# A change to a kernel

A Trainium2 kernel in raw Bass. Each change is traced through the code before it is run; then its result is given, and at the end why.

## The inputs

The reference program's inputs, by name, type and shape:

~~~text
x: float32 [1250, 768]
src: int32 [40000]
dst: int32 [40000]
edge_type_3: int32 [40000]
node_type_3: int32 [1250]
L0_gnn_node_emb: float32 [3, 128]
L0_gnn_w_rel1: float32 [3, 896, 896]
L0_gnn_w_root1: float32 [896, 896]
L0_gnn_b1: float32 [896]
L0_gnn_w_rel2: float32 [3, 896, 768]
L0_gnn_w_root2: float32 [896, 768]
L0_gnn_b2: float32 [768]
L0_gnn_w_rel3: float32 [3, 768, 768]
L0_gnn_w_root3: float32 [768, 768]
L0_gnn_b3: float32 [768]
L0_ffn_router_w: float32 [768, 8]
L0_ffn_wi: float32 [8, 768, 384]
L0_ffn_wo: float32 [8, 384, 768]
L1_gnn_W: float32 [768, 768]
L1_gnn_b: float32 [768]
L1_ffn_norm1_w: float32 [768]
L1_ffn_norm1_b: float32 [768]
L1_ffn_qkv_w: float32 [2304, 768]
L1_ffn_qkv_b: float32 [2304]
L1_ffn_proj_w: float32 [768, 768]
L1_ffn_proj_b: float32 [768]
L1_ffn_norm2_w: float32 [768]
L1_ffn_norm2_b: float32 [768]
L1_ffn_w_gate: float32 [768, 8]
L1_ffn_W1: float32 [8, 768, 384]
L1_ffn_b1: float32 [8, 384]
L1_ffn_W2: float32 [8, 384, 768]
L1_ffn_b2: float32 [8, 768]
~~~

## The kernel

This version passes the check below. Parts that the changes do not touch are left out, as marked.

~~~python
from contextlib import ExitStack
import concourse.bass as bass
from concourse import mybir
F32, F16 = mybir.dt.float32, mybir.dt.float16
I32, U32, U16 = mybir.dt.int32, mybir.dt.uint32, mybir.dt.uint16
ALU = mybir.AluOpType
ACT = mybir.ActivationFunctionType
AX_X = mybir.AxisListType.X
N = 1250
TP = 125
NT = N // TP
D = 768
KD = D // 128
NREL = 3
EP = 125
NBUCKET = NREL * NT
EXPERTS = 8
HID = 384
KH = HID // 128
# ... lines 20 to 24 left out
TYPE_ROWS = 35
NODE_COLS = ((0, 418), (418, 416), (834, 416))
BANKS3 = ((0, 512), (512, 512), (1024, 226))
PICKS = {"m0": 1, "m1": 2}
SLOT_TILES = {tag: (n * N + 127 * EXPERTS) // 128 for tag, n in PICKS.items()}
TABLE_COLS = {tag: n + 1 for tag, n in SLOT_TILES.items()}
SUM_COLS = ((0, 4), (4, 3), (7, 3))
SUM_BANKS = ((4, 5, 6), (7, 0, 1))
SPREAD = ((0, 112), (112, TP))
PARTS = 16 * len(SPREAD)
HALF = N // 2
# ... lines 36 to 41 left out
def build(nc, a, out):
    E = a["src"].shape[0]
    EJ = E // EP
# ... lines 45 to 47 left out
    with ctx:
        sems = {}
        def sem(name):
            if name not in sems:
                sems[name] = ctx.enter_context(nc.semaphore(name))
            return sems[name]
        def sb(name, shape, dt=F32, scope=ctx):
            return scope.enter_context(nc.sbuf_tensor(name, shape, dt))
        ident = sb("ident", [128, 128])
# ... lines 57 to 61 left out
        rstd = sb("rstd", [128, NT])
# ... lines 63 to 70 stand in the diff
        ones_col = sb("ones_col", [128, 2], F16)
        eye8 = sb("eye8", [128, EXPERTS])
# ... lines 73 to 75 left out
        top_idx_f = sb("top_idx_f", [128, NT, 8])
        logit = sb("logit", [128, NT, EXPERTS])
        row_max = sb("row_max", [128, 2, NT], F16)
        soft = sb("soft", [128, NT, EXPERTS])
        share = sb("share", [128, 4, NT])
# ... lines 81 to 91 left out
        mt = ExitStack()
# ... lines 93 to 100 left out
        chosen16 = sb("chosen16", [128, NT, EXPERTS], F16, mt)
        expert_slot = sb("expert_slot", [128, NT, EXPERTS], F32, mt)
# ... lines 103 to 117 stand in the diff
        mt.close()
        hT_hi = sb("hT_hi", [128, 7, N], F16)
        hT_lo = sb("hT_lo", [128, 7, N], F16)
        hT_hi_flat, hT_lo_flat = (t[:, :, :].rearrange("p k n -> p (k n)") for t in (hT_hi, hT_lo))
        acc = sb("acc", [128, NT, 896])
# ... lines 123 to 129 left out
        onehot.close()
        y = ExitStack()
# ... lines 132 to 138 stand in the diff
        src1 = sb("src1", [128, EJ], F32, edge)
        perm_tile = sb("perm_tile", [128, PERM_RING, ETILES + 1], F16, edge)
# ... lines 141 to 143 left out
        early_rows = [[sb(f"early_{q}{r}", [128, NT, 448], F16, early) for q in ("hi", "lo")] for r in range(NREL - 1)]
# ... lines 145 to 147 left out
        early_rows.append([sb(f"early_{q}2", [128, NT, 448], F16, early) for q in ("hi", "lo")])
# ... lines 149 to 155 left out
        kind = sb("kind", [128, EJ], F32, edge)
# ... lines 157 to 171 left out
        lane_i = sb("lane_i", [128, EJ], I32, edge)
        tile_i = sb("tile_i", [128, EJ], I32, edge)
# ... lines 174 to 180 stand in the diff
        stage = sb("stage", [128, 2, D], F32, e0)
# ... lines 182 to 188 stand in the diff
        packed_rows = sb("packed_rows", [128, 3, 2, D], F16, e1)
# ... lines 190 to 197 stand in the diff
        gcn_stage = sb("gcn_stage", [128, 2, D], F32, e2)
        e2.close()
# ... lines 200 to 222 left out
        ot_hi = sb("ot_hi", [128, N], F16, at)
# ... lines 224 to 235 stand in the diff
            pieces.append((src, k, cols, done, value))
# ... lines 237 to 258 left out
        def w_of(g):
            _, k, cols, _, _ = pieces[g]
# ... lines 261 to 264 left out
        def row(reg3, i, lo, hi, parts=TP):
            return reg3[:parts, bass.ds(i, 1), lo:hi].rearrange("p o n -> p (o n)")
        def cols(t2, start, n, parts=128):
            return t2[:parts, bass.ds(start, n)]
        def spread(eng, dst, src, name):
            for lo, hi in SPREAD:
                eng.dma_start(dst(lo, hi), src(lo, hi)).then_inc(sem(name), 16)
# ... lines 272 to 274 left out
        def node_view(v):
            v = v.rearrange("(t p) d -> p t d", p=TP)
            return lambda lo, hi: v[lo:hi]
# ... lines 278 to 324 left out
        def nth(tag):
            return {"m0": 1, "m1": 2}[tag]
# ... lines 327 to 333 left out
        def _(sp):
# ... lines 335 to 348 left out
            def load_experts(tag, split, region, value):
                w1, w2 = expert_weights[tag]
                for x in range(EXPERTS):
                    if x:
                        sp.wait_ge(sem("w1_split"), 3 * (block_of(tag) + x))
                    else:
                        sp.wait_ge(sem("w_split"), split)
                    sp.dma_start(wraw[:, 0:KD * HID].rearrange("p (k n) -> p k n", k=KD),
                                 w1[x].rearrange("(k p) n -> p k n", p=128)).then_inc(sem("w1_in"), 16)
                    if x == 0:
                        for m in range(NT):
                            sp.wait_ge(sem("pack_low"), NT * nth(tag) - NT + m + 1)
# ... lines 361 to 363 left out
                        sp.wait_ge(sem(region), value)
                    else:
# ... lines 366 to 381 stand in the diff
            load_experts("m1", len(pieces), "pr_free", 4 + 2 * NT * 6)
        @block.gpsimd
        def _(pool):
            pool.iota(pidx[:, 0:1], [[0, 1]], base=0, channel_multiplier=1,
                      allow_small_or_imprecise_dtypes=True).then_inc(sem("iota_ready"), 1)
            pool.iota(iota_n[:, :], [[1, N]], base=0, channel_multiplier=0,
# ... lines 388 to 400 stand in the diff
            def split_to(last):
                while split[0] <= min(last, len(pieces) - 1):
# ... lines 403 to 412 left out
                    pool.tensor_tensor(lo, raw, hi, ALU.subtract).then_inc(sem("w_split"), 1)
# ... lines 414 to 422 left out
            for m in range(NT):
                pool.wait_ge(sem("variance"), 1 + powers("n1") + m)
# ... lines 425 to 437 stand in the diff
                pool.nop().then_inc(sem(f"{tag}_out_free"), 2)
# ... lines 439 to 448 left out
                for t in range(SLOT_TILES[tag]):
                    if t + 2 < TABLE_COLS[tag]:
                        gather(t + 2)
                    if t:
                        pool.wait_ge(sem(f"{tag}_scattered"), 16 * t)
                        pool.nop().then_inc(sem(f"{tag}_out_free"), 1)
# ... lines 455 to 457 left out
                    if tag == "m0":
                        pool.indirect_dma_start(moe_dram[tag][:, :], rows_of_tile, out_ring[:, t % 2, :], None
# ... lines 460 to 466 stand in the diff
            move_rows("m0")
# ... lines 468 to 479 left out
            split_to(proj_pieces[0])
# ... lines 481 to 486 stand in the diff
            act.dma_start(qk_bias[:, :], a["qk_b"]).then_inc(sem("consts_in"), 16)
            act.dma_start(b1_cols[:, :], a["b1x"]).then_inc(sem("consts_in"), 16)
            act.dma_start(router32[:, :, :], a["router"].rearrange("(k p) n -> p k n", p=128)).then_inc(sem("consts_in"), 16)
            act.dma_start(root_raw[:, :], a["root1"][D:896, :]).then_inc(sem("types_in"), 16)
# ... lines 491 to 501 stand in the diff
                    act.wait_ge(sem("t_full"), turned_before(tag) + job + 1)
# ... lines 503 to 505 left out
            def transposed(tag, K, func, pack=None, staged_rows=None, also=lambda m: None):
                for m in range(NT):
                    if pack:
                        act.wait_ge(sem("staged"), staged_before(tag) + m + 1)
                        if m >= 3:
                            act.wait_ge(sem(f"{pack}_rows_out{m % 3}"), PARTS * (m // 3))
# ... lines 512 to 590 left out
            def adjacency(first, last):
                with act.Fori(first, last) as bq:
                    for q in range(4):
                        act.wait_ge(sem("adj_full"), 4 * bq + q + 1)
                        act.activation(row(adj, 2 * bq + q // 2, HALF * (q % 2), HALF * (q % 2 + 1)),
                                       ps[:TP, 2 * q:2 * q + 2, :].rearrange("p a b -> p (a b)")[:, :HALF],
                                       ACT.Copy).then_inc(sem("adj_free"), 1)
            adjacency(0, 9)
# ... lines 599 to 604 stand in the diff
                transposed(f"t{L}", LAYERS[L][0], ACT.Relu)
                relational(L)
            def split_high(tag, x, parts):
                for i in parts:
# ... lines 609 to 613 left out
                    act.activation(hi[:, x % 2, c], raw[:, c], ACT.Copy).then_inc(sem(f"{name}_high"), 1)
            def tokens_high(tag, t):
                act.wait_ge(sem(f"{tag}_turned"), t + 1)
                act.activation(gt_hi[:, :, :].rearrange("p k n -> p (k n)"),
# ... lines 618 to 626 stand in the diff
                    for hc in range(KH):
                        act.wait_ge(sem(f"{tag}_h_full"), KH * t + hc + 1)
                        p = ps[:, 6 + hc % 2, 0:128]
                        if tag == "m0":
                            act.activation(ht_hi[:, hc, :], p, ACT.Relu).then_inc(sem("m0_h_high"), 1)
                        else:
                            b = b1_cols[:, x * KH + hc:x * KH + hc + 1]
                            act.activation(gelu32[:, hc, :], p, ACT.Gelu, bias=b)
                            act.activation(ht_hi[:, hc, :], p, ACT.Gelu, bias=b).then_inc(sem("m1_h_high"), 1)
                        if hc < 2:
                            nxt(hc)
                    tokens_high(tag, t + 1)
                    nxt(2)
                    act.wait_ge(sem(f"{tag}_o_full"), 2 * t + 1)
                    act.wait_ge(sem(f"{tag}_out_free"), t + 1)
                    act.activation(row(out_ring, t % 2, 0, 384, 128), ps[:, 4, 0:384], ACT.Copy,
                                   scale=slot_gate[:, bass.ds(t, 1)]).then_inc(sem(f"{tag}_o_left"), 1)
                    nxt(3, 4, 5)
                for x in range(EXPERTS):
                    lo = act.value_load(expert_start_i[0:1, x:x + 1], min_val=0, max_val=SLOT_TILES[tag])
                    hi = act.value_load(expert_start_i[0:1, x + 1:x + 2], min_val=1, max_val=SLOT_TILES[tag])
                    with act.Fori(lo, lo + 1) as t:
                        if x + 1 < EXPERTS:
                            tile(x, t, lambda *parts: split_high(tag, x + 1, parts))
                        else:
                            tile(x, t)
                    with act.If(lo + 1 < hi):
                        with act.Fori(lo + 1, hi) as t:
                            tile(x, t)
                act.wait_ge(sem(f"{tag}_o_left"), hi + 1)
                act.nop().then_inc(sem(f"{tag}_o_left"), SLOT_TILES[tag])
                act.wait_ge(sem(f"{tag}_scattered"), 16 * SLOT_TILES[tag])
                for h in range(2 if tag == "m0" else 0):
                    spread(act, lambda lo, hi: first_back[lo:hi, 5 * h:5 * h + 5, :],
                           node_view(moe_dram[tag][5 * h * TP:(5 * h + 5) * TP, :]), f"{tag}_back{h}")
# ... lines 662 to 665 left out
            act.activation(soft[:TP, :, :], logit[:TP, :, :], ACT.Exp).then_inc(sem("soft_exp"), 1)
            for i, n in enumerate((4, 3, 3)):
                act.wait_ge(sem(f"m0_rows_out{i}"), PARTS * n)
            split_high("m0", 0, range(3))
            for s in range(NT):
                act.wait_ge(sem("edge_sums"), s + 1)
                for q, (t0, n) in enumerate(SUM_COLS):
                    ins = act.activation(adj[:TP, 2 * NT + s, t0 * TP:(t0 + n) * TP], ps[:TP, SUM_BANKS[s % 2][q], 0:n * TP], ACT.Copy)
                ins.then_inc(sem("adj_sum"), 1)
            split_high("m0", 0, range(3, 6))
            experts("m0")
            spread(act, lambda lo, hi: bias_b[lo:hi, 0:D], all_rows(a["gcn_b"]), "bias_in")
            for m in range(NT):
                act.wait_ge(sem("staged"), staged_before("n2") + m + 1)
                act.activation(rows_hi[:TP, m, :], gcn_stage[:TP, m % 2, :], ACT.Copy).then_inc(sem("y_high"), 1)
            spread(act, lambda lo, hi: n1_w[lo:hi, :], all_rows(a["n1_w"]), "affine_in")
# ... lines 682 to 688 left out
            spread(act, lambda lo, hi: bias_b[lo:hi, 0:D], all_rows(a["v_b"]), "bias_in")
# ... lines 690 to 699 stand in the diff
                        m = 2 * i + u
                        act.wait_ge(sem("v_biased"), NT * c + m + 1)
                        act.activation(v_parts[:TP, bass.ds(m, 1), 6 * c:6 * c + 6, 0:HD].rearrange("p o h d -> p (o h) d"),
                                       p32_flat[:TP, 384 * u:384 * (u + 1)].rearrange("p (h d) -> p h d", d=HD),
                                       ACT.Copy).then_inc(sem("v_high"), 1)
            act.wait_ge(sem("v_low"), 2 + 2 * NT)
            spread(act, lambda lo, hi: bias_b[lo:hi, 0:D], all_rows(a["proj_b"]), "bias_in")
            act.nop().then_inc(sem("exp_done"), 5)
# ... lines 708 to 723 left out
            for j in range(HEADS // 2):
# ... lines 725 to 746 left out
                for t, (c0, w) in enumerate(((0, 500), (500, 500), (1000, 250))):
# ... lines 748 to 750 left out
                    act.activation(ot_hi[:, c0:c0 + w], ps[:, 5 + t, 0:w], ACT.Copy).then_inc(sem("ot_high"), 1)
# ... lines 752 to 757 left out
            transposed("n5", KD, ACT.Copy, "m1", stage)
# ... lines 759 to 769 stand in the diff
            act.wait_ge(sem("stored"), 16)
        @block.vector
        def _(dve):
            count = [0]
            def then(ins):
                count[0] += 1
                ins.then_inc(sem("dve_step"), 1)
                dve.wait_ge(sem("dve_step"), count[0])
            def signal(ins, name, value):
                ins.then_inc(sem(name), 1)
                dve.wait_ge(sem(name), value)
            def bcast(col, n):
                return col.to_broadcast([TP, NT, n])
# ... lines 783 to 789 stand in the diff
            dve.tensor_scalar(pick_col[:, :], iota_n[:, :184], 60.0, None, ALU.is_equal)
# ... lines 791 to 795 left out
            dve.wait_ge(sem("edges_in"), 3 * PARTS)
# ... lines 797 to 801 left out
            for b in range(HALVES):
                dve.tensor_scalar(mask[:EP, b, :], bucket[:EP, :], float(b), None, ALU.is_equal).then_inc(sem("masks"), 1)
# ... lines 804 to 835 left out
            def permute(j, k):
                dve.wait_ge(sem("perm_free"), j + 1)
                lane = cols(lane_f, j, 1, EP)
# ... lines 839 to 902 left out
            def types_low(n):
                dve.wait_ge(sem("type_high"), n + 1)
                low = type_part(n)[32:TYPE_ROWS]
# ... lines 906 to 927 left out
            def add_x(c, m):
                i = NT * c + m
                av = acc[:TP, m, 384 * c:384 * (c + 1)]
# ... lines 931 to 934 left out
            def last_rows():
                for i in range(NT + 3):
                    if i < NT:
                        av = acc[:TP, i, 384:D]
# ... lines 939 to 1057 left out
            dve.nop().then_inc(sem("ones_ready"), 1)
# ... lines 1059 to 1062 left out
            then(dve.scalar_tensor_tensor(inv_cnt[:TP, :, :], cnt, 1.0, inv_cnt[:TP, :, :], ALU.min, ALU.mult))
# ... lines 1064 to 1069 stand in the diff
                dve.wait_ge(sem("logits"), NT * nth(tag))
# ... lines 1071 to 1078 left out
            def slots(tag):
                picks = PICKS[tag]
# ... lines 1081 to 1085 left out
                if picks == 1:
                    signal(dve.tensor_copy(chosen16[:TP, :, :], chosen[:TP, 0, :, :]), "chosen", nth(tag))
# ... lines 1088 to 1093 stand in the diff
                then(dve.tensor_scalar(expert_tiles_i[:, :], expert_tiles_i[:, :], 7, None, ALU.arith_shift_right))
# ... lines 1095 to 1100 left out
                then(dve.tensor_scalar(expert_slot0[:, :], expert_start[:, 0:EXPERTS], 128.0, None, ALU.mult))
                for m in range(NT):
# ... lines 1103 to 1108 stand in the diff
                    s, tile, lane = (token_slot_i[:TP, i, c, :] for i in range(3))
# ... lines 1110 to 1126 stand in the diff
                    c = slice(D * (i % 3), D * (i % 3 + 1))
# ... lines 1128 to 1131 left out
            def tokens_low(tag, t):
                dve.wait_ge(sem(f"{tag}_turned"), t + 1)
                dve.tensor_copy(gt_lo[:, :, :].rearrange("p k n -> p (k n)"),
# ... lines 1135 to 1146 stand in the diff
                def tile(t, nxt=lambda *parts: None):
                    for hc in range(KH):
                        dve.wait_ge(sem(f"{tag}_h_high"), KH * t + hc + 1)
# ... lines 1150 to 1177 left out
                dve.nop().then_inc(sem(f"{tag}_o_right"), SLOT_TILES[tag])
            logits_in("m0")
            dve.tensor_tensor(logit[:TP, :, :], logit[:TP, :, :], top_val[:TP, :, 0:1].to_broadcast([TP, NT, EXPERTS]),
                              ALU.subtract).then_inc(sem("soft_in"), 1)
            dve.wait_ge(sem("soft_exp"), 1)
# ... lines 1183 to 1188 stand in the diff
                tiles = range(5 * h, 5 * h + 5)
                dve.wait_ge(sem(f"m0_back{h}"), PARTS)
                av = acc[:TP, 5 * h:5 * h + 5, 0:D]
# ... lines 1192 to 1230 left out
            def gcn_row(m):
                dve.wait_ge(sem("y_full"), 24 * NT + m + 1)
                for c in range(2):
                    av = acc[:TP, m, 384 * c:384 * (c + 1)]
# ... lines 1235 to 1288 left out
            dve.wait_ge(sem("x3_out"), 2 * PARTS)
# ... lines 1290 to 1311 left out
            def projected(j, ms):
                for m in ms:
                    for c in range(2):
                        dve.wait_ge(sem("pr_full"), 2 * NT * j + 2 * m + c + 1)
                        av = acc[:TP, m, 384 * c:384 * (c + 1)]
# ... lines 1317 to 1381 left out
            dve.tensor_tensor(share[:TP, 0, :], top_val[:TP, :, 1:2].rearrange("p m o -> p (m o)"),
                              top_val[:TP, :, 0:1].rearrange("p m o -> p (m o)"), ALU.subtract).then_inc(sem("soft_in"), 1)
            dve.wait_ge(sem("soft_exp"), 2)
# ... lines 1385 to 1409 stand in the diff
            for b in range(HALVES):
# ... lines 1411 to 1617 left out
            def staged(tag, router=None):
                def ready(m):
                    pe.wait_ge(sem("staged"), staged_before(tag) + m + 1)
                if router:
                    pe.wait_ge(sem("router"), nth(router))
                transposed(tag, KD, lambda m, k: stage[:TP, m % 2, 128 * k:128 * (k + 1)], ready, router)
            def ranks(tag):
                pe.wait_ge(sem("chosen"), nth(tag))
# ... lines 1626 to 1629 left out
                              start=False, stop=(d == NT - 1))
# ... lines 1631 to 1636 stand in the diff
                    lhs = row(rows_ring, t % 3, 128 * k, 128 * (k + 1), 128)
# ... lines 1638 to 1640 left out
            def experts(tag):
                turn_tokens(tag, 0)
                for x in range(EXPERTS):
                    w1h, w1l = (w[:, x % 2, 0:KD * HID].rearrange("p (k n) -> p k n", k=KD) for w in (whi, wlo))
                    w2h, w2l = (w[:, x % 2, :].rearrange("p (k n) -> p k n", k=KH) for w in (w2_hi, w2_lo))
                    lo = pe.value_load(expert_start_i[0:1, x:x + 1], min_val=0, max_val=SLOT_TILES[tag])
                    hi = pe.value_load(expert_start_i[0:1, x + 1:x + 2], min_val=1, max_val=SLOT_TILES[tag])
                    pe.wait_ge(sem("w1_split"), 3 * (block_of(tag) + x + 1))
                    pe.wait_ge(sem("w2_split"), 3 * (block_of(tag) + x + 1))
                    with pe.Fori(lo, hi) as t:
                        pe.wait_ge(sem(f"{tag}_tokens_high"), t + 1)
                        pe.wait_ge(sem(f"{tag}_tokens_low"), t + 1)
                        for hc in range(KH):
                            f = slice(128 * hc, 128 * hc + 128)
                            if hc == 2:
                                pe.wait_ge(sem(f"{tag}_h_low"), KH * t + 1)
                            for k in range(KD):
                                p = ps[:, 6 + hc % 2, 0:128]
                                pe.matmul(p, w1h[:, k, f], gt_hi[:, k, :], start=(k == 0), stop=False)
                                pe.matmul(p, w1h[:, k, f], gt_lo[:, k, :], start=False, stop=False)
                                ins = pe.matmul(p, w1l[:, k, f], gt_hi[:, k, :], start=False, stop=(k == KD - 1))
                            ins.then_inc(sem(f"{tag}_h_full"), 1)
                        turn_tokens(tag, t + 1)
                        pe.wait_ge(sem(f"{tag}_h_low"), KH * (t + 1))
# ... lines 1665 to 1674 stand in the diff
                pe.nop().then_inc(sem(f"{tag}_turned"), TABLE_COLS[tag])
            def edge_sums(s):
                if s == 1:
                    pe.wait_ge(sem("soft_in"), 1)
                if s >= 2:
                    pe.wait_ge(sem("adj_sum"), s - 1)
                for q, (t0, n) in enumerate(SUM_COLS):
                    own = t0 <= s < t0 + n
                    p = ps[:TP, SUM_BANKS[s % 2][q], :]
                    for r in range(NREL):
                        ins = pe.matmul(p[:, 0:n * TP], ident16[:TP, :TP], adj[:TP, NT * r + s, t0 * TP:(t0 + n) * TP],
                                        start=(r == 0), stop=(r == NREL - 1 and not own))
                    if own:
                        ins = pe.matmul(p[:, (s - t0) * TP:(s - t0 + 1) * TP], ident16[:TP, :TP], ident16[:TP, :TP],
                                        start=False, stop=True)
                ins.then_inc(sem("edge_sums"), 1)
# ... lines 1691 to 1696 stand in the diff
            def source_sums(k, s):
                pe.wait_ge(sem("y_free"), 2 + 24 * NT + s + 1)
                for x in (rows_hi, rows_lo):
                    for q, (c0, w) in enumerate(NODE_COLS):
# ... lines 1701 to 1794 left out
            for j in range(HEADS // 2):
# ... lines 1796 to 1815 left out
                def values(qc, h2):
                    n = 10 * j + 2 * qc + h2
                    pe.wait_ge(sem("p_low"), 2 + 5 * n + 5)
                    for u in range(2):
                        pe.wait_ge(sem("o_free"), 2 * n + u + 1)
                        p = ps[:, 5 + u, 0:HD + 1]
                        for kt in range(NT):
                            ph, pl = p_hi[:TP, h2, kt, u * TP:u * TP + 128], p_lo[:TP, h2, kt, u * TP:u * TP + 128]
                            v = v_parts[:TP, kt, 2 * j + h2, :]
                            pe.matmul(p, ph, v[:, 0:HD + 1], start=(kt == 0), stop=False)
                            pe.matmul(p[:, 0:HD], ph, v[:, HD + 1:129], start=False, stop=False)
                            ins = pe.matmul(p, pl, v[:, 0:HD + 1], start=False, stop=(kt == NT - 1))
                        ins.then_inc(sem("pv_full"), 1)
# ... lines 1829 to 1849 left out
                if more:
# ... lines 1851 to 1870 stand in the diff
# ... lines 1871 to 1903 left out
~~~

## The check

Each version is built for the chip and then run in the instruction-level simulator with its race detector on. The run must end, and the outputs must be finite and agree with the reference within bounds. A version can fail by a data race, a semaphore race, a deadlock, NaN or inf, wrong values, a read of memory that it has not written, or a refusal by the build. The simulator fills memory that was never written with NaN and refuses most reads of bytes that still belong to an earlier tile.

## Change 1, to the kernel above

~~~diff
--- before.py
+++ after.py
@@ -63,8 +63,10 @@
         scaled = sb("scaled", [128, NT])
         two_rstd = sb("two_rstd", [128, NT, 2])
         minus_half = sb("minus_half", [128, NT])
-        gates = sb("gates", [128, NT, EXPERTS])
-        token = sb("token", [128, NT])
+        token1 = sb("token1", [128, NT])
+        token_row = sb("token_row", [128, NT], U32)
+        lanes = sb("lanes", [128, 128], F16)
+        pad_row = sb("pad_row", [128, TABLE_COLS["m1"]])
         ident16 = sb("ident16", [128, 128], F16)
         one_of = sb("one_of", [128, 128], F16)
         before = sb("before", [128, 128], F16)
@@ -103,15 +105,19 @@
         picked_slot = sb("picked_slot", [128, NT, EXPERTS], F32, mt)
         token_slot = sb("token_slot", [128, 2, NT], F32, mt)
         token_slot_i = sb("token_slot_i", [128, 3, 2, NT], I32, mt)
-        token_addr_f = sb("token_addr_f", [128, 2, NT], F32, mt)
-        token_addr = sb("token_addr", [128, 2, NT], U32, mt)
-        records = sb("records", [128, 2, NT, 4], F32, mt)
+        token_lane = sb("token_lane", [128, 2, NT], F16, mt)
+        token_tile = sb("token_tile", [128, 2, NT], F16, mt)
+        share_hi = sb("share_hi", [128, 2, NT], F16, mt)
+        share_lo = sb("share_lo", [128, 2, NT], F32, mt)
+        in_lane = sb("in_lane", [128, 2, NT, 128], F16, mt)
+        in_tile = sb("in_tile", [128, NT, TABLE_COLS["m1"]], F16, mt)
+        tile_values = sb("tile_values", [128, 2, NT, 3, TABLE_COLS["m1"]], F16, mt)
         expert_tiles_f = sb("expert_tiles_f", [128, EXPERTS], F32, mt)
         expert_tiles_i = sb("expert_tiles_i", [128, EXPERTS], I32, mt)
         expert_start = sb("expert_start", [128, EXPERTS + 1], F32, mt)
         expert_start_i = sb("expert_start_i", [128, EXPERTS + 1], I32, mt)
         expert_slot0 = sb("expert_slot0", [128, EXPERTS], F32, mt)
-        table = sb("table", [128, TABLE_COLS["m1"], 4], F32, mt)
+        no_token = sb("no_token", [128, TABLE_COLS["m1"]], F32, mt)
         gather_row = sb("gather_row", [128, TABLE_COLS["m1"]], U32, mt)
         scatter_row = sb("scatter_row", [128, TABLE_COLS["m1"]], U32, mt)
         slot_gate = sb("slot_gate", [128, TABLE_COLS["m1"]], F32, mt)
@@ -132,7 +138,6 @@
         y_hi = sb("y_hi", [128, NT, 448], F16, y)
         y_lo = sb("y_lo", [128, NT, 448], F16, y)
         edge = ExitStack()
-        pad_records = [sb(f"pad_records{i}", [128, cols, 4], F32, edge) for i, cols in enumerate(TABLE_COLS.values())]
         lane_f = sb("lane_f", [128, EJ], F32, edge)
         tile_f = sb("tile_f", [128, EJ], F32, edge)
         dst1 = sb("dst1", [128, EJ], F32, edge)
@@ -174,7 +179,12 @@
         root_raw = sb("root_raw", [128, 896], F32, edge)
         edge.close()
         adj_all = sb("adj", [128, NBUCKET * N + 4], F16, y)
+        b2_parts = sb("b2_parts", [40, D], F16, y)
+        b2_pick = sb("b2_pick", [40, EXPERTS, 128], F16, y)
         adj = adj_all[:, 0:NBUCKET * N].rearrange("p (b n) -> p b n", n=N)
+        b2 = ExitStack()
+        b2_raw = sb("b2_raw", [40, D], F32, b2)
+        b2.close()
         x_half = sb("x_half", [128, 2, 384], F32, y)
         y.close()
         e0 = ExitStack()
@@ -182,7 +192,6 @@
         w2_first = ExitStack()
         w2_raw_first = sb("w2_raw_first", [128, KH * D], F32, w2_first)
         w2_first.close()
-        again = sb("again", [128, 2, D], F32, e0)
         ln_w = sb("ln_w", [128, D], F32, e0)
         ln_b = sb("ln_b", [128, D], F32, e0)
         e1 = ExitStack()
@@ -190,8 +199,6 @@
         w2_raw = sb("w2_raw", [128, KH * D], F32, e1)
         w2_hi = sb("w2_hi", [128, 2, KH * D], F16, e1)
         w2_lo = sb("w2_lo", [128, 2, KH * D], F16, e1)
-        gate_t = sb("gate_t", [EXPERTS, N], F32, e1)
-        b2_rows = sb("b2_rows", [EXPERTS, D], F32, e1)
         e1.close()
         e2 = ExitStack()
         first_back = sb("first_back", [128, NT, D], F32, e2)
@@ -224,12 +231,10 @@
         ot_lo = sb("ot_lo", [128, N], F16, at)
         at.close()
         ps = ctx.enter_context(nc.psum_tensor("ps", [128, 8, 512], F32))
-        x3_dram = nc.dram_tensor("x3_dram", [N, D], F32, kind="Internal").ap()
         early_dram = nc.dram_tensor("early_products", [2 * NREL, 2, TP, NT * 448], F16, kind="Internal").ap()
         rows_dram = nc.dram_tensor("token_rows", [N, 2 * D], F16, kind="Internal").ap()
-        table_dram, moe_dram = {}, {}
+        moe_dram = {}
         for tag, cols_ in TABLE_COLS.items():
-            table_dram[tag] = nc.dram_tensor(f"table_{tag}", [128 * cols_, 4], F32, kind="Internal").ap()
             moe_dram[tag] = nc.dram_tensor(f"moe_{tag}", [N + 128 * cols_, D], F32, kind="Internal").ap()
         pieces = []
         def piece(src, k, cols, done, value):
@@ -366,16 +371,6 @@
                         sp.wait_ge(sem("w2_split"), 3 * (block_of(tag) + x))
                     sp.dma_start(w2_raw_of(tag)[:, :].rearrange("p (k n) -> p k n", k=KH),
                                  w2[x].rearrange("(k p) n -> p k n", p=128)).then_inc(sem("w2_in"), 16)
-                    if x == 0 and tag == "m1":
-                        for m in range(NT):
-                            if m >= 2:
-                                sp.wait_ge(sem("last_sum"), m - 1)
-                            spread(sp, lambda lo, hi: again[lo:hi, m % 2, :],
-                                   lambda lo, hi: x3_dram[m * TP + lo:m * TP + hi, :], f"last_in{m % 2}")
-                        for h in range(2):
-                            sp.wait_ge(sem("gb_free"), NT * (h + 1))
-                            spread(sp, node_view(moe_dram["m1"][5 * h * TP:(5 * h + 5) * TP, :]),
-                                   lambda lo, hi: acc[lo:hi, 5 * h:5 * h + 5, 0:D], "base_out")
             load_pieces(0, first_part)
             load_experts("m0", first_part, "z_full", 18 * NT)
             load_pieces(first_part, len(pieces))
@@ -388,13 +383,12 @@
                       allow_small_or_imprecise_dtypes=True).then_inc(sem("iota_ready"), 1)
             pool.iota(eye8[:, :], [[1, EXPERTS]], base=0, channel_multiplier=0,
                       allow_small_or_imprecise_dtypes=True).then_inc(sem("iota_ready"), 1)
-            pool.iota(token[:, :], [[TP, NT]], base=0, channel_multiplier=1,
+            pool.iota(token1[:, :], [[TP, NT]], base=1, channel_multiplier=1,
                       allow_small_or_imprecise_dtypes=True).then_inc(sem("iota_ready"), 1)
-            for t, (tag, cols_) in zip(pad_records, TABLE_COLS.items()):
-                pool.memset(t[:, :, 0:1], 0.0)
-                pool.memset(t[:, :, 2:4], 0.0)
-                pool.iota(t[:, :, 1:2].rearrange("p a o -> p (a o)"), [[1, cols_]], base=N,
-                          channel_multiplier=cols_, allow_small_or_imprecise_dtypes=True).then_inc(sem("pad_ready"), 1)
+            pool.iota(lanes[:, :], [[1, 128]], base=0, channel_multiplier=0,
+                      allow_small_or_imprecise_dtypes=True).then_inc(sem("iota_ready"), 1)
+            pool.iota(pad_row[:, :], [[128, TABLE_COLS["m1"]]], base=N + 1, channel_multiplier=1,
+                      allow_small_or_imprecise_dtypes=True).then_inc(sem("iota_ready"), 1)
             pool.memset(emb_t[:, :], 0.0).then_inc(sem("pad_ready"), 1)
             pool.memset(minus_half[:, :], -0.5).then_inc(sem("half_ready"), 1)
             split = [FIRST_LATE]
@@ -425,13 +419,6 @@
                 pool.tensor_tensor(rstd[:TP, m:m + 1], rstd[:TP, m:m + 1], minus_half[:TP, 0:1], ALU.pow
                                    ).then_inc(sem("rstd_ready"), 1)
             def move_rows(tag):
-                pool.wait_ge(sem("padded"), 32)
-                pool.wait_ge(sem("records"), nth(tag))
-                for c in range(PICKS[tag]):
-                    for m in range(NT):
-                        pool.indirect_dma_start(table_dram[tag][:, :],
-                                                bass.IndirectOffsetOnAxis(ap=token_addr[:TP, c, m:m + 1], axis=0),
-                                                records[:TP, c, m, :], None).then_inc(sem(f"{tag}_records_out"), 16)
                 pool.wait_ge(sem(f"{tag}_table"), 1)
                 for i, n in enumerate((4, 3, 3)):
                     pool.wait_ge(sem(f"{tag}_rows_out{i}"), PARTS * n)
@@ -460,7 +447,7 @@
                                                 ).then_inc(sem("m0_scattered"), 16)
                     else:
                         if t == 0:
-                            pool.wait_ge(sem("base_out"), 2 * PARTS)
+                            pool.wait_ge(sem("base_out"), 16 * NT)
                         pool.indirect_dma_start(moe_dram[tag][:, :], rows_of_tile, out_ring[:, t % 2, :], None,
                                                 compute_op=ALU.add).then_inc(sem("m1_scattered"), 16)
                 pool.wait_ge(sem(f"{tag}_gathered"), 16 * TABLE_COLS[tag])
@@ -481,6 +468,10 @@
             for j in range(HEADS // 2 - 1):
                 split_to(proj_pieces[j + 1])
             power("n5", rstd)
+            pool.wait_ge(sem("x3_out"), 2 * PARTS)
+            for m in range(NT):
+                pool.indirect_dma_start(moe_dram["m1"][:, :], bass.IndirectOffsetOnAxis(ap=token_row[:TP, m:m + 1], axis=0),
+                                        acc[:TP, m, 0:D], None, compute_op=ALU.add).then_inc(sem("base_out"), 16)
             move_rows("m1")
         @block.scalar
         def _(act):
@@ -491,11 +482,9 @@
             act.dma_start(type_rows, a["node_type"].rearrange("p m -> (p m)").rearrange("(o n) -> o n", o=1
                           ).broadcast_to([TYPE_ROWS, N])).then_inc(sem("types_in"), 16)
             spread(act, lambda lo, hi: bias_b[lo:hi, 0:896], all_rows(a["b1"]), "bias_in")
-            act.wait_ge(sem("pad_ready"), 3)
+            act.wait_ge(sem("pad_ready"), 1)
             for c in (0, 32):
                 act.dma_start(emb_t[:, c:c + 3], a["emb"].rearrange("t d -> d t"), allow_slow_non_contiguous=True).then_inc(sem("types_in"), 16)
-            for t, d in zip(pad_records, table_dram.values()):
-                act.dma_start(d.rearrange("(p t) f -> p t f", p=128), t[:, :, :]).then_inc(sem("padded"), 16)
             def transposed_tile(tag, K, func, m, bank):
                 for q, (k0, k1) in enumerate(((0, 4), (4, K))):
                     job = 2 * m + q
@@ -599,6 +588,8 @@
             act.wait_ge(sem("early_out2"), 2 * EARLY_STORES)
             adjacency(9, NBUCKET // 2)
             relational(0)
+            for c in (0, 32):
+                act.dma_start(b2_raw[c:c + EXPERTS, :], a["b2x"]).then_inc(sem("b2_in"), 16)
             for L in (1, 2):
                 act.wait_ge(sem("y_free"), 2 + 8 * NT * L)
                 spread(act, lambda lo, hi: bias_b[lo:hi, 0:D], all_rows(a[f"b{L + 1}"]), "bias_in")
@@ -618,9 +609,6 @@
                                ps[:, 0:2, :].rearrange("p a b -> p (a b)")[:, 0:D], ACT.Copy
                                ).then_inc(sem(f"{tag}_tokens_high"), 1)
             def experts(tag):
-                act.wait_ge(sem(f"{tag}_records_out"), 16 * NT * PICKS[tag])
-                act.dma_start(table[:, 0:TABLE_COLS[tag], :], table_dram[tag].rearrange("(p t) f -> p t f", p=128)
-                              ).then_inc(sem(f"{tag}_table_in"), 16)
                 tokens_high(tag, 0)
                 act.wait_ge(sem(f"{tag}_table"), 1)
                 def tile(x, t, nxt=lambda *parts: None):
@@ -690,10 +678,10 @@
             for m in range(NT):
                 if m == 6:
                     act.wait_ge(sem("gcn_added"), 2 * 5)
-                    spread(act, node_view(x3_dram[0:5 * TP, :]), lambda lo, hi: acc[lo:hi, 0:5, 0:D], "x3_out")
+                    spread(act, node_view(moe_dram["m1"][0:5 * TP, :]), lambda lo, hi: acc[lo:hi, 0:5, 0:D], "x3_out")
                 transposed_tile("n4", KD, ACT.Copy, m, 2)
             act.wait_ge(sem("gcn_added"), 2 * NT)
-            spread(act, node_view(x3_dram[5 * TP:, :]), lambda lo, hi: acc[lo:hi, 5:NT, 0:D], "x3_out")
+            spread(act, node_view(moe_dram["m1"][5 * TP:N, :]), lambda lo, hi: acc[lo:hi, 5:NT, 0:D], "x3_out")
             for c in range(2):
                 with act.Fori(0, NT // 2) as i:
                     for u in range(2):
@@ -759,11 +747,6 @@
             act.wait_ge(sem("soft_in"), 2)
             act.activation(share[:TP, 1, :], share[:TP, 0, :], ACT.Exp).then_inc(sem("soft_exp"), 1)
             split_high("m1", 0, range(6))
-            act.dma_start(b2_rows[:, :], a["b2x"]).then_inc(sem("b2_in"), 16)
-            for q in range(3):
-                act.wait_ge(sem("gt_full"), q + 1)
-                w = 500 if q < 2 else 250
-                act.activation(gate_t[:, 500 * q:500 * q + w], ps[0:EXPERTS, 4 + q, 0:w], ACT.Copy).then_inc(sem("gt_done"), 1)
             experts("m1")
             whole = lambda t: t.rearrange("n d -> (n d)").rearrange("(p f) -> p f", f=3000)
             act.dma_start(whole(out), whole(moe_dram["m1"][0:N, :])).then_inc(sem("stored"), 16)
@@ -783,7 +766,7 @@
             dve.memset(zeros[:, :], 0.0)
             dve.memset(slot[:EP, :, :], 0.0)
             dve.memset(cum[:, 0:1], 0.0)
-            dve.wait_ge(sem("iota_ready"), 4)
+            dve.wait_ge(sem("iota_ready"), 6)
             then(dve.tensor_scalar(ident[:, :], iota_n[:, :128], pidx[:, 0:1], None, ALU.is_equal))
             dve.memset(one_of[:, :], 1.0)
             dve.tensor_scalar(ident16[:, :], iota_n[:, :128], pidx[:, 0:1], None, ALU.is_equal)
@@ -1064,6 +1047,18 @@
             then(dve.tensor_reduce(dinv[:TP, :], cnt, AX_X, ALU.add))
             dve.tensor_scalar(dinv[:TP, :], dinv[:TP, :], 1.0, None, ALU.add).then_inc(sem("variance"), 1)
             relational(0)
+            dve.tensor_scalar(token_row[:TP, :], token1[:TP, :], -1.0, None, ALU.add)
+            then(dve.memset(b2_parts[:, :], 0.0))
+            then(dve.memset(b2_pick[:, :, :], 0.0))
+            dve.wait_ge(sem("b2_in"), 32)
+            for c in (0, 32):
+                p = slice(c, c + EXPERTS)
+                dve.tensor_copy(b2_pick[p, :, :], ident[p, p].rearrange("p (x o) -> p x o", o=1
+                                                                         ).to_broadcast([EXPERTS, EXPERTS, 128]))
+                ins = dve.tensor_copy(b2_parts[p, :], b2_raw[p, :])
+            then(ins)
+            p = slice(32, 32 + EXPERTS)
+            dve.tensor_tensor(b2_parts[p, :], b2_raw[p, :], b2_parts[p, :], ALU.subtract).then_inc(sem("b2_split"), 1)
             for L in (1, 2):
                 relational(L)
             def logits_in(tag):
@@ -1088,6 +1083,13 @@
                 else:
                     signal(dve.tensor_tensor(chosen16[:TP, :, :], chosen[:TP, 0, :, :], chosen[:TP, 1, :, :], ALU.add),
                            "chosen", nth(tag))
+                for c in range(picks):
+                    ins = dve.tensor_copy(share_hi[:TP, c, :], share[:TP, 0 if tag == "m0" else 2 + c, :])
+                then(ins)
+                for c in range(picks):
+                    ins = dve.tensor_tensor(share_lo[:TP, c, :], share[:TP, 0 if tag == "m0" else 2 + c, :],
+                                            share_hi[:TP, c, :], ALU.subtract)
+                then(ins)
                 dve.wait_ge(sem("ranked"), nth(tag))
                 then(dve.tensor_scalar(expert_tiles_f[:, :], ps[:, 3, 0:EXPERTS], 127.0, None, ALU.add))
                 then(dve.tensor_copy(expert_tiles_i[:, :], expert_tiles_f[:, :]))
@@ -1103,6 +1105,9 @@
                     ins = dve.tensor_tensor(expert_slot[:TP, m, :], ps[:TP, 2, m * EXPERTS:(m + 1) * EXPERTS],
                                             expert_slot0[:TP, :], ALU.add)
                 then(ins)
+                cols_ = TABLE_COLS[tag]
+                wide = lambda t, w: t.rearrange("p (m o) -> p m o", o=1).to_broadcast([TP, NT, w])
+                rows = lambda t, w: t.rearrange("p (o n) -> p o n", o=1).to_broadcast([TP, NT, w])
                 for c in range(picks):
                     then(dve.tensor_tensor(picked_slot[:TP, :, :], chosen[:TP, c, :, :], expert_slot[:TP, :, :], ALU.mult))
                     then(dve.tensor_reduce(token_slot[:TP, c, :], picked_slot[:TP, :, :], AX_X, ALU.add))
@@ -1110,17 +1115,25 @@
                     then(dve.tensor_copy(s, token_slot[:TP, c, :]))
                     dve.tensor_scalar(tile, s, 7, None, ALU.arith_shift_right)
                     then(dve.tensor_scalar(lane, s, 127, None, ALU.bitwise_and))
-                    then(dve.tensor_copy(token_addr_f[:TP, c, :], lane))
-                    then(dve.scalar_tensor_tensor(token_addr_f[:TP, c, :], token_addr_f[:TP, c, :], float(TABLE_COLS[tag]),
-                                                  tile, ALU.mult, ALU.add))
-                    dve.tensor_copy(token_addr[:TP, c, :], token_addr_f[:TP, c, :])
-                    col = lambda f: records[:TP, c, :, f:f + 1].rearrange("p m o -> p (m o)")
-                    dve.tensor_copy(col(0), token[:TP, :])
-                    dve.tensor_copy(col(1), token[:TP, :])
-                    dve.tensor_copy(col(2), share[:TP, 0 if tag == "m0" else 2 + c, :])
-                    ins = dve.memset(records[:TP, c, :, 3:4], 0.0)
-                then(ins)
-                dve.nop().then_inc(sem("records"), 1)
+                    dve.tensor_copy(token_tile[:TP, c, :], tile)
+                    then(dve.tensor_copy(token_lane[:TP, c, :], lane))
+                    then(dve.tensor_tensor(in_tile[:TP, :, 0:cols_], rows(lanes[:TP, 0:cols_], cols_),
+                                           wide(token_tile[:TP, c, :], cols_), ALU.is_equal))
+                    for f, v in enumerate((token1[:TP, :], share[:TP, 0 if tag == "m0" else 2 + c, :], share_lo[:TP, c, :])):
+                        dve.tensor_tensor(tile_values[:TP, c, :, f, 0:cols_], in_tile[:TP, :, 0:cols_], wide(v, cols_), ALU.mult)
+                    signal(dve.tensor_tensor(in_lane[:TP, c, :, :], rows(lanes[:TP, :], 128),
+                                             wide(token_lane[:TP, c, :], 128), ALU.is_equal),
+                           "placed", PICKS["m0"] * (nth(tag) - 1) + c + 1)
+            def slot_rows(tag):
+                cols_ = TABLE_COLS[tag]
+                found, gate, low = (ps[:, 3, 32 * f:32 * f + cols_] for f in range(3))
+                dve.wait_ge(sem("tabled"), nth(tag))
+                dve.tensor_scalar(gather_row[:, 0:cols_], found, -1.0, 0.0, ALU.add, ALU.max)
+                dve.tensor_copy(slot_gate[:, 0:cols_], gate)
+                then(dve.scalar_tensor_tensor(no_token[:, 0:cols_], found, 0.0, pad_row[:, 0:cols_], ALU.is_equal, ALU.mult))
+                dve.tensor_tensor(slot_gate[:, 0:cols_], slot_gate[:, 0:cols_], low, ALU.add)
+                then(dve.scalar_tensor_tensor(scatter_row[:, 0:cols_], found, -1.0, no_token[:, 0:cols_], ALU.add, ALU.add))
+                dve.nop().then_inc(sem(f"{tag}_table"), 1)
             def split_low(tag, x, parts):
                 for i in parts:
                     name = ("w1", "w2")[i // 3]
@@ -1135,12 +1148,6 @@
                                 ps[:, 2:4, :].rearrange("p a b -> p (a b)")[:, 0:D]
                                 ).then_inc(sem(f"{tag}_tokens_low"), 1)
             def experts(tag):
-                dve.wait_ge(sem(f"{tag}_table_in"), 16)
-                col = lambda f: table[:, 0:TABLE_COLS[tag], f:f + 1].rearrange("p t o -> p (t o)")
-                for t, f in ((gather_row, 0), (scatter_row, 1), (slot_gate, 2)):
-                    ins = dve.tensor_copy(t[:, 0:TABLE_COLS[tag]], col(f))
-                then(ins)
-                dve.nop().then_inc(sem(f"{tag}_table"), 1)
                 dve.nop().then_inc(sem(f"{tag}_o_left"), 1)
                 dve.nop().then_inc(sem(f"{tag}_o_right"), 1)
                 tokens_low(tag, 0)
@@ -1183,6 +1190,7 @@
             then(dve.tensor_reduce(share[:TP, 0, :], soft[:TP, :, :], AX_X, ALU.add))
             then(dve.reciprocal(share[:TP, 0, :], share[:TP, 0, :]))
             slots("m0")
+            slot_rows("m0")
             split_low("m0", 0, range(6))
             experts("m0")
             def half_rows(h):
@@ -1385,25 +1393,9 @@
             then(dve.tensor_scalar(share[:TP, 2, :], share[:TP, 1, :], 1.0, None, ALU.add))
             then(dve.reciprocal(share[:TP, 2, :], share[:TP, 2, :]))
             then(dve.tensor_tensor(share[:TP, 3, :], share[:TP, 1, :], share[:TP, 2, :], ALU.mult))
-            for m in range(NT):
-                dve.tensor_scalar(gates[:TP, m, :], eye8[:TP, :], top_idx_f[:TP, m, 0:1], share[:TP, 2, m:m + 1],
-                                  ALU.is_equal, ALU.mult)
-                ins = dve.tensor_scalar(soft[:TP, m, :], eye8[:TP, :], top_idx_f[:TP, m, 1:2], share[:TP, 3, m:m + 1],
-                                        ALU.is_equal, ALU.mult)
-            then(ins)
-            signal(dve.tensor_tensor(gates[:TP, :, :], gates[:TP, :, :], soft[:TP, :, :], ALU.add), "gates_ready", 1)
             slots("m1")
+            slot_rows("m1")
             split_low("m1", 0, range(6))
-            for m in range(NT):
-                dve.wait_ge(sem(f"last_in{m % 2}"), PARTS * (m // 2 + 1))
-                dve.tensor_tensor(acc[:TP, m, 0:D], acc[:TP, m, 0:D], again[:TP, m % 2, :], ALU.add
-                                  ).then_inc(sem("last_sum"), 1)
-            for m in range(NT):
-                dve.wait_ge(sem("last_sum"), m + 1)
-                for c in range(2):
-                    dve.wait_ge(sem("gb_full"), 2 * m + c + 1)
-                    av = acc[:TP, m, 384 * c:384 * (c + 1)]
-                    dve.tensor_tensor(av, ps[:TP, c + 4 * (m % 2), 0:384], av, ALU.add).then_inc(sem("gb_free"), 1)
             experts("m1")
         @block.tensor
         def _(pe):
@@ -1631,6 +1623,15 @@
                 for m in range(NT):
                     ins = pe.matmul(ps[:, 3, 0:EXPERTS], one_of[:TP, :], chosen16[:TP, m, :], start=(m == 0), stop=(m == NT - 1))
                 ins.then_inc(sem("ranked"), 1)
+            def table(tag):
+                cols_ = TABLE_COLS[tag]
+                for c in range(PICKS[tag]):
+                    pe.wait_ge(sem("placed"), PICKS["m0"] * (nth(tag) - 1) + c + 1)
+                    for m in range(NT):
+                        ins = pe.matmul(ps[:, 3, 0:96].rearrange("p (f t) -> p f t", f=3)[:, :, 0:cols_],
+                                        in_lane[:TP, c, m, :], tile_values[:TP, c, m, :, 0:cols_],
+                                        start=(c == 0 and m == 0), stop=(c == PICKS[tag] - 1 and m == NT - 1))
+                ins.then_inc(sem("tabled"), 1)
             def turn_tokens(tag, t):
                 pe.wait_ge(sem(f"{tag}_gathered"), 16 * (t + 1))
                 for k in range(2 * KD):
@@ -1665,10 +1666,13 @@
                         pe.wait_ge(sem(f"{tag}_o_left"), t + 1)
                         pe.wait_ge(sem(f"{tag}_o_right"), t + 1)
                         for c in range(2):
+                            if tag == "m1":
+                                pe.matmul(ps[:, 4 + c, 0:384], b2_pick[:, x, :], b2_parts[:, 384 * c:384 * (c + 1)],
+                                          start=True, stop=False)
                             for k in range(KH):
                                 ins = three(ps[:, 4 + c, 0:384], (ht_hi[:, k, :], ht_lo[:, k, :]),
                                             (w2h[:, k, 384 * c:384 * (c + 1)], w2l[:, k, 384 * c:384 * (c + 1)]),
-                                            k == 0, k == KH - 1)
+                                            tag == "m0" and k == 0, k == KH - 1)
                             ins.then_inc(sem(f"{tag}_o_full"), 1)
                 pe.wait_ge(sem(f"{tag}_tokens_high"), hi + 1)
                 pe.wait_ge(sem(f"{tag}_tokens_low"), hi + 1)
@@ -1691,6 +1695,8 @@
             edge_sums(0)
             ranks("m0")
             for s in range(1, NT):
+                if s == 5:
+                    table("m0")
                 edge_sums(s)
             pe.wait_ge(sem("adj_sum"), NT)
             experts("m0")
@@ -1851,20 +1857,8 @@
                     rows_maxima(j + 1)
             staged("n5", "m1")
             ranks("m1")
-            pe.wait_ge(sem("gates_ready"), 1)
-            for q in range(3):
-                for m in range(4 * q, min(4 * q + 4, NT)):
-                    ins = pe.transpose(ps[0:EXPERTS, 4 + q, (m % 4) * TP:(m % 4 + 1) * TP], gates[:TP, m, :], ident[:TP, :TP])
-                ins.then_inc(sem("gt_full"), 1)
-            pe.wait_ge(sem("gt_done"), 3)
-            pe.wait_ge(sem("b2_in"), 16)
-            for m in range(NT):
-                for c in range(2):
-                    if m >= 2:
-                        pe.wait_ge(sem("gb_free"), 2 * (m - 2) + c + 1)
-                    pe.matmul(ps[:TP, c + 4 * (m % 2), 0:384], gate_t[:, m * TP:(m + 1) * TP], b2_rows[:, 384 * c:384 * (c + 1)],
-                              start=True, stop=True).then_inc(sem("gb_full"), 1)
-            pe.wait_ge(sem("gb_free"), 2 * NT)
+            table("m1")
+            pe.wait_ge(sem("b2_split"), 1)
             experts("m1")
 def kernel(**x):
     import numpy as np
~~~

### Trace

1. The diff, in order.
   - Persistent tiles: `gates` and `token` go; `token1`, `token_row`, `lanes`, `pad_row` come.
   - mt scope: `records`, `token_addr*`, `table` go; `token_lane`, `token_tile`, `share_hi`, `share_lo`, `in_lane`, `in_tile`, `tile_values`, `no_token` come.
   - edge: `pad_records` goes. y: `b2_parts` and `b2_pick` come, and `b2_raw` shares bytes with `x_half`.
   - e0/e1: `again`, `gate_t`, `b2_rows` go.
   - DRAM: `x3_dram` and `table_dram` go; x3 now lands in `moe_dram["m1"]`.
   - SP: the read-back of x3 and the old `base_out` go.
   - Pool: two new iotas, no record scatter, ten accumulating DMAs on `base_out`.
   - ACT: `b2_in` moves early; the table load and the gate transposes' copies go.
   - DVE: b2 split, `placed`, `slot_rows`; the gates go.
   - PE: `table(tag)` in bank 3, a bias matmul in banks 4 and 5, the gate products go.

2. Counts. `iota_ready` gets pidx, iota_n, eye8, token1, lanes, pad_row = 6, and DVE waits 6. `pad_ready` now gets 1 from `emb_t`, and ACT waits 1. Further waiters, if any, are left out.

3. Table sizes. SLOT_TILES: m0 (1250+1016)//128 = 17, m1 (2500+1016)//128 = 27, so there are 18 and 28 columns. Each field takes 32 columns, three make 96 of bank 3, and 28 < 32. The output slice is [128,3,cols]; `in_lane` is [125,128] and `tile_values` [125,3,cols]. Shapes agree, output is fp32, operands are fp16 in SBUF.

4. Are the values exact? `token1` is at most 1250, exact in fp16, times a 0/1 mask. The gate goes as fp16(share) plus fp16(share - share_hi). `share_lo` is computed after `then(ins)` on the copies, so no stale read. A slot has at most one token, so each sum has one nonzero term.

5. `slot_rows`. Found token: gather = token, scatter = found-1. Empty: gather = max(-1,0) = 0, scatter = -1 + (1251+128t+p) = 1250+128t+p. For m1 the last is 1250+3456+127, inside N+128*28; for m0 1250+2176+127, inside N+128*18. Scatter rows are unique within one tile's DMA. `no_token` is waited on before `scatter_row` reads it, and that wait also follows the `slot_gate` copy. Each DVE instruction has only one PSUM tensor input. Good.

6. Semaphore `placed`. m0: value 1*(1-1)+0+1 = 1. m1: 2, then 3. PE waits the same. The second pick rewrites `in_tile` only after the first `signal` wait, by which time the earlier readers on this queue are past; `tile_values` and `in_lane` are indexed by c, so PE's reads of c=0 are untouched.

7. Bank 3 conflict? `ranks` writes banks 2 and 3; DVE reads both (`expert_tiles_f`, `expert_slot`) with `then` before it signals `placed`, and only then does PE write bank 3 again. `start` is only on c=0, m=0. The Trainium skill's PSUM page says it clears bits over the whole bank, but nothing else accumulates in bank 3. Edge sums use 4,5,6 and 7,0,1. `turn_tokens` waits on the gathers, which wait on `{tag}_table`, which follows the last DVE read of bank 3. Closed.

8. Deadlock at s == 5? PE waits `placed` 1. DVE needs `ranked` (issued after edge_sums(0)) and `soft_exp` (ACT issues it before its `adj_sum` loop). Neither needs s >= 5. ACT holds in `edge_sums` 6 until PE goes on; DVE does not wait for ACT there. `split_low` comes only after `tabled`. No cycle.

9. Does mt outgrow hT_hi/hT_lo (35000 bytes) and reach `acc`? Eight lines are left out; from uses they fit rows_ring 9216, out_ring 6144, gt 3072, ht 1536, gelu32 1536, chosen 640, which is an inference. Printed ones: 160+320+320+80+240, then 40+40+40+80, in_lane 5120, in_tile 560, tile_values 3360, small 168, four of 112. That gives about 33.1 KB, under 35000. It fits on this estimate, though not by much.

10. Moved overlays. Without `again`, e1 and e2 move down 6144 bytes. Offsets from y's base: w2_raw_first 6144..15360, packed_rows 12288..21504, w2_hi 30720..39936, w2_lo to 49152, first_back 12288..43008, gcn_stage 43008..49152. Does packed_rows meet w2_raw_first during m0? adj starts at 17920 and its early rows are live until the edge sums, so packed_rows, formerly at 18432, already overlapped live adj and could not serve m0's packing; the choice of buffer is in left-out lines. first_back is loaded after `m0_scattered`, which follows PE's use of every w2 split, hence the reads of w2_raw_first. adj rows 20..29 start at 67920, above everything here.

11. b2 lifetime. y_hi+y_lo 17920, adj_all 75008, so b2_parts is at 92928..94464 and b2_pick to 96512. They must live through attention until m1, after y is closed. Printed later tiles stay below 55 KB; the attention tiles (v_parts about 31 KB and others) are partly left out, so their end cannot be formed. b2_raw takes 96512..99584, exactly x_half. The loads of x_half are left out. DVE consumes b2_raw before its relational(1); whether x_half's traffic lies beyond that is not printed.

12. b2 values. `b2_in`: two DMAs, 32, DVE waits 32. Both memsets are waited on. Rows 0..7 hold hi, rows 32..39 fp16 then raw minus it; operands of that subtract both start at partition 32. b2_pick rows x and 32+x are one for expert x, the rest zero. K=40, every row written. PE waits `b2_split` 1 before m1's experts.

13. Bias matmul. start=True on banks 4+c, after the `o_left`/`o_right` waits; `three` then gets first=False for m1, `k == 0` for m0. Result is gate*(W2h + b2), the same as the removed gates product. Pad slots have gate 0.

14. New base. ACT writes x3 into rows 0..624 and 625..1249: two spreads of 32 = 64 = 2*PARTS, which Pool awaits. `token_row` = TP*m+p is written by DVE long before. Ten DMAs add acc to distinct rows, 160 increments; Pool waits `16 * NT` before t == 0. The DMA page warns that accumulates beside another access to the same bytes lose data; both waits stand there, and the ten touch different rows. Is acc final? `power("n5")` has waited the variances of all ten rows, which come after the projected sums; the removed `last_sum` and `gb` additions were the later printed writers. The store waits on `m1_scattered`.

15. Removed waits: `padded`, `records`, `table_in` guarded only removed buffers. `gb_free` and `gt_done` guarded banks 4 to 6; those writers are gone as well, and the m1 experts' banks are now preceded only by `staged`/`ranks`/`table`.

16. Weighing. No printed line gives a failure. The riskiest new access is Pool's accumulate into `moe_dram["m1"]`, closed by the `x3_out` wait before it and `base_out` 16*NT after. Residual risk is the overlay of b2_parts and b2_raw, whose neighbours are left out. Forecast: it should pass.

Verdict before the run: it passes the check (chance of passing: 77 in 100).

### Result

The version passed the check. It also gave the right result on a Trainium2 chip.

## Why change 1 passed

A near version read memory that it had not written, or went out of bounds:

~~~text
RuntimeError: Attempt to read data for sbuf tensor adj (id: 122) accessed memory that's potentially conflicting with
  - w2_hi (line 56, 
~~~

From that version to this one:

~~~diff
--- before.py
+++ after.py
@@ -29,5 +29,4 @@
 SLOT_TILES = {tag: (n * N + 127 * EXPERTS) // 128 for tag, n in PICKS.items()}
 TABLE_COLS = {tag: n + 1 for tag, n in SLOT_TILES.items()}
-EARLY_SUMS = 4
 SUM_COLS = ((0, 4), (4, 3), (7, 3))
 SUM_BANKS = ((4, 5, 6), (7, 0, 1))
@@ -657,15 +656,11 @@
                 act.wait_ge(sem(f"m0_rows_out{i}"), PARTS * n)
             split_high("m0", 0, range(3))
-            def edge_sums(s):
+            for s in range(NT):
                 act.wait_ge(sem("edge_sums"), s + 1)
                 for q, (t0, n) in enumerate(SUM_COLS):
                     ins = act.activation(adj[:TP, 2 * NT + s, t0 * TP:(t0 + n) * TP], ps[:TP, SUM_BANKS[s % 2][q], 0:n * TP], ACT.Copy)
                 ins.then_inc(sem("adj_sum"), 1)
-            for s in range(EARLY_SUMS):
-                edge_sums(s)
             split_high("m0", 0, range(3, 6))
             experts("m0")
-            for s in range(EARLY_SUMS, NT):
-                edge_sums(s)
             spread(act, lambda lo, hi: bias_b[lo:hi, 0:D], all_rows(a["gcn_b"]), "bias_in")
             for m in range(NT):
@@ -1700,14 +1695,10 @@
             edge_sums(0)
             ranks("m0")
-            for s in range(1, EARLY_SUMS):
-                edge_sums(s)
-            table("m0")
-            pe.wait_ge(sem("adj_sum"), EARLY_SUMS)
-            experts("m0")
-            pe.wait_ge(sem("m0_o_left"), SLOT_TILES["m0"] + 2)
-            pe.wait_ge(sem("m0_o_right"), SLOT_TILES["m0"] + 2)
-            for s in range(EARLY_SUMS, NT):
+            for s in range(1, NT):
+                if s == 5:
+                    table("m0")
                 edge_sums(s)
             pe.wait_ge(sem("adj_sum"), NT)
+            experts("m0")
             def source_sums(k, s):
                 pe.wait_ge(sem("y_free"), 2 + 24 * NT + s + 1)
~~~

The easiest break is the overlay of the expert weights on the edge matrix. From y's base, `adj` starts at byte 17920 in rows of 2500 bytes. With `again` gone, `w2_hi` takes 30720 to 39936, over parts of adj rows 5 to 8. `edge_sums(s)` reads rows s, 10+s and 20+s.

The order keeps it right. PE runs `for s in range(1, NT)` before `experts("m0")`. ACT waits `sem("edge_sums")` at s + 1 up to 10, and only then issues `split_high("m0", 0, range(3, 6))`, which fills `w2_hi`. The sums go to rows 20 to 29, from byte 67920, above `w2_lo`'s end at 49152.

The near version ran only `EARLY_SUMS` = 4 sums first, then split `w2_hi` and ran the experts. It read adj for s = 4 to 9 afterwards. Row 4 ends at 30420 and is clear of `w2_hi`; row 5 starts there and is not. The message names `adj` and `w2_hi`; that s = 5 trips first is likely, as it names no row. The deciding rule, a refused read of bytes written under another tile, comes from the message and the stated check.

The trace in hindsight. The forecast was right. Step 10 was the deciding place but closed only part of it: it listed `w2_hi` at 30720..39936 and tested `packed_rows` and rows 20..29. It never set adj rows 5 to 8 against the order of `split_high("m0", 0, range(3, 6))`.

Step 15 is false: "`gb_free` and `gt_done` guarded banks 4 to 6". The gate transposes used 4 to 6, but the `gb` products used `c + 4 * (m % 2)`, banks 0, 1, 4 and 5.

Step 9's inferred sizes, step 10's choice of packing buffer, step 11's attention tiles and `x_half` loads, and step 14's variance order rested on left-out lines. The pass settles that none of these fails in the simulator, and the chip run gave the right result.

To carry over. When a buffer's removal moves overlaid tiles, or a loop is split around another phase, compute which rows of the old tile the new one covers, and check that the last read of those rows is waited for before the first write.
